# A change to a kernel

A Trainium2 kernel in Tile for eight cores. Each change is traced through the code before it is run; then its result is given, and at the end why.

## The inputs

From the reference program:

~~~python
kernel_name = 'mk_prb_d1_jaxref_r8_5c60a5'
~~~

The reference program's inputs, by name, type and shape, before any split over the cores:

~~~text
L0_attn_x: bfloat16 [16, 256, 128]
L0_attn_Wq: bfloat16 [128, 128]
L0_attn_bq: bfloat16 [128]
L0_attn_Wk: bfloat16 [128, 128]
L0_attn_bk: bfloat16 [128]
L0_attn_Wv: bfloat16 [128, 128]
L0_attn_bv: bfloat16 [128]
L0_attn_Wo: bfloat16 [128, 128]
L0_attn_bo: bfloat16 [128]
L0_attn_R: bfloat16 [8, 8]
L0_ffn_router_w: bfloat16 [8, 128]
L0_ffn_w1: bfloat16 [8, 512, 128]
L0_ffn_b1: bfloat16 [8, 512]
L0_ffn_w2: bfloat16 [8, 128, 512]
L0_ffn_b2: bfloat16 [8, 128]
~~~

## The kernel

This version passes the check below.

~~~python
import math
from concourse import mybir
BF = mybir.dt.bfloat16
F32 = mybir.dt.float32
U32 = mybir.dt.uint32
AF = mybir.ActivationFunctionType
ALU = mybir.AluOpType
AX = mybir.AxisListType
ET = mybir.EngineType
E, NT, C = 8, 4, 128
MESH = ("core_a", "core_b", "hbm")
AG = "R p f -> S p R f"
def input_shard_spec():
    return {
        "L0_attn_x": (MESH, None, None),
        "L0_ffn_w1": (MESH, None, None),
        "L0_ffn_b1": (MESH, None),
        "L0_ffn_w2": (MESH, None, None),
    }
def kernel(tc, ins, outs):
    nc = tc.nc
    with tc.sbuf_pool(name="const", bufs=1) as cp, tc.sbuf_pool(name="work", bufs=1) as wp, \
            tc.sbuf_pool(name="hp", bufs=12) as hp, tc.sbuf_pool(name="tmpp", bufs=3) as tmpp, \
            tc.psum_pool(name="at", bufs=2) as atp, tc.psum_pool(name="hq", bufs=4) as hqp, \
            tc.psum_pool(name="yp", bufs=2) as yp:
        with tc.manual_schedule(engines={ET.PE, ET.Activation, ET.DVE, ET.Pool, ET.SP}):
            body(tc, nc, ins, outs, cp, wp, hp, tmpp, atp, hqp, yp)
def body(tc, nc, ins, outs, cp, wp, hp, tmpp, atp, hqp, yp):
    x = ins["L0_attn_x"]
    W = [ins["L0_attn_W" + s] for s in "qkvo"]
    bq, bk, bv, bo = (ins["L0_attn_b" + s] for s in "qkvo")
    R = ins["L0_attn_R"]
    rw = ins["L0_ffn_router_w"]
    w1, b1, w2, b2 = (ins["L0_ffn_" + s] for s in ("w1", "b1", "w2", "b2"))
    out = outs[0]
    D = C - 1
    x_sb = cp.tile([128, NT, C], BF, name="x_sb")
    w1n = cp.tile([128, 4, C], BF, name="w1n")
    w2n = cp.tile([128, 512], BF, name="w2n")
    wn = cp.tile([128, 4, C], BF, name="wn")
    b1n = cp.tile([128, 4], BF, name="b1n")
    rw_sb = cp.tile([E, C], BF, name="rw_sb")
    w1f = cp.tile([128, 4, C], BF, name="w1f")
    wf = cp.tile([128, 3, C], BF, name="wf")
    bG = cp.tile([128, C], BF, name="bG")
    Rr = cp.tile([8, 8], BF, name="Rr")
    nc.scalar.dma_start(out=w1n[:], in_=w1[0, :, :].rearrange("(p j) c -> p j c", j=4))
    nc.sync.dma_start(out=x_sb[:].rearrange("p (b j) c -> p b j c", b=2), in_=x[:, :, :].rearrange("b (p j) c -> p b j c", j=2))
    nc.scalar.dma_start(out=b1n[:], in_=b1[0, :].rearrange("(p j) -> p j", j=4))
    nc.sync.dma_start(out=w2n[:], in_=w2[0, :, :])
    nc.scalar.dma_start(out=wn[:, 0, :], in_=W[0][:, :])
    nc.sync.dma_start(out=wn[:, 1, :], in_=W[1][:, :])
    nc.sync.dma_start(out=wn[:, 2, :], in_=W[2][:, :])
    nc.scalar.preload_act_table_set("natural_log_exp_and_others")
    nc.sync.dma_start(out=rw_sb[:], in_=rw[:, :])
    nc.sync.dma_start(out=Rr[:], in_=R[:, :])
    nc.sync.dma_start(out=wn[:, 3, :], in_=W[3][:, :])
    ones = cp.tile([128, 128], BF, name="ones")
    nc.vector.memset(ones[:], 1.0)
    ident = cp.tile([128, 128], BF, name="ident")
    nc.gpsimd.affine_select(out=ident[:], in_=ones[:], compare_op=ALU.is_equal, fill=0.0, base=0, pattern=[[-1, 128]], channel_multiplier=1)
    warm = cp.tile([128, 512], BF, name="warm")
    nc.vector.memset(warm[:], 1.0)
    eps = cp.tile([128, 1], F32, name="eps")
    nc.vector.memset(eps[:], 1e-5)
    eps8 = cp.tile([128, 1], F32, name="eps8")
    nc.vector.memset(eps8[:], 1e-8)
    xn = wp.tile([128, NT, C], BF, name="xn")
    nc.vector.memset(xn[:, :, D:C], 1.0)
    gateb = wp.tile([128, NT, C], BF, name="gateb")
    nc.vector.memset(gateb[:], 0.0)
    nc.vector.memset(gateb[:, :, 32:33], 1.0)
    nc.vector.memset(bG[:], 0.0)
    nc.sync.dma_start(out=bG[0:8, :], in_=b2[:, :])
    nc.sync.dma_start(out=bG[32:33, :], in_=bo[:].rearrange("(o c) -> o c", o=1))
    bd = cp.tile([128, 16, 8], BF, name="bd")
    nc.gpsimd.affine_select(out=bd[:], in_=ones[:].rearrange("p (h m) -> p h m", m=8), compare_op=ALU.is_ge, fill=0.0, base=0, pattern=[[-8, 16], [0, 8]], channel_multiplier=1)
    nc.gpsimd.affine_select(out=bd[:], in_=bd[:], compare_op=ALU.is_ge, fill=0.0, base=7, pattern=[[8, 16], [0, 8]], channel_multiplier=-1)
    bdf = bd[:].rearrange("p h m -> p (h m)")
    for k, bb in enumerate((bq, bk, bv)):
        nc.gpsimd.dma_start(out=wf[:, k, D:C], in_=bb[:].rearrange("(p o) -> p o", o=1))
    sel8 = cp.tile([8, 16, 8], BF, name="sel8")
    nc.gpsimd.tensor_copy(sel8[:], ident[0:8, 0:8].rearrange("p (o m) -> p o m", o=1).broadcast_to([8, 16, 8]))
    def warmup(n, cols=512):
        ps = atp.tile([128, 512], F32, name="wps", tag="at")
        for _ in range(n):
            nc.tensor.matmul(ps[:, 0:cols], lhsT=ones[:], rhs=warm[:, 0:cols], start=True, stop=True)
    warmup(5)
    def tr(ps, srcs, at=0):
        for i, s in enumerate(srcs):
            nc.tensor.transpose(ps[:, at + i * 128:at + (i + 1) * 128], s, ident[:])
    def tps(pool, tag):
        return pool.tile([128, 1024], BF, name="tps", tag=tag)
    w1o = wp.tile([128, 512], BF, name="w1o")
    w2o = wp.tile([128, 512], BF, name="w2o")
    w1a = wp.tile([128, E, 512], BF, name="w1a")
    w2a = wp.tile([128, E, 512], BF, name="w2a")
    every = [wp.tile([128, 8, 256], BF, name=f"every{b}") for b in range(2)]
    ps1 = [tps(hqp, "h"), tps(hqp, "h")]
    for k in range(2):
        js = slice(2 * k, 2 * k + 2)
        nc.vector.tensor_tensor(w1f[:, js, 0:D], w1n[:, js, 0:D], w1n[:, js, D:C].broadcast_to([128, 2, D]), ALU.subtract)
        if k == 0:
            nc.vector.tensor_copy(w1f[:, :, D:C], b1n[:].rearrange("p (j o) -> p j o", o=1))
    for k in range(2):
        tr(ps1[k], [w1f[:, 2 * k + j, :] for j in range(2)])
    nc.scalar.copy(w1o[:, 0:256], ps1[0][:, 0:256])
    st = wp.tile([128, NT, 6], F32, name="st")
    mv = wp.tile([128, NT, 2], F32, name="mv")
    lnv = wp.tile([128, NT, 1], F32, name="lnv")
    rstd = wp.tile([128, NT, 1], F32, name="rstd")
    for t in range(NT):
        nc.vector.bn_stats(st[:, t, :], x_sb[:, t, :])
    nc.vector.tensor_copy(w1o[:, 256:512], ps1[1][:, 0:256])
    for t in range(NT):
        nc.vector.bn_aggr(mv[:, t, :], st[:, t, :])
    nc.scalar.activation(lnv[:], mv[:, :, 1:2], AF.Ln, bias=eps[:])
    nc.scalar.activation(rstd[:], lnv[:], AF.Exp, scale=-0.5)
    w2v = w2n[:].rearrange("c (p j) -> c j p", j=4)
    ps2 = tps(hqp, "h")
    tr(ps2, [w2v[:, j, :] for j in range(4)])
    nc.vector.tensor_copy(w2o[:], ps2[:, 0:512])
    xT = wp.tile([128, 512], BF, name="xT")
    xnT = wp.tile([128, 512], BF, name="xnT")
    ps3 = tps(hqp, "h")
    tr(ps3, [x_sb[:, t, :] for t in range(NT)])
    nc.scalar.copy(xT[:], ps3[:, 0:512])
    with tc.collective(replica_groups=[list(range(8))], shared_outs=[w1a[:], w2a[:], every[0][:], every[1][:]], sems=4) as cc:
        for k, (dst, src) in enumerate(((w1a, w1o), (w2a, w2o))):
            inc = cc.remote_dma_broadcast_einops(dst[:], src[:], remote_sem=cc.sems[k], repeat=AG)
            cc.wait_inc(cc.sems[k], inc, acquire=[dst[:]])
        for t in range(NT):
            nc.vector.tensor_scalar(xn[:, t, 0:D], x_sb[:, t, 0:D], mv[:, t, 0:1], rstd[:, t, :], ALU.subtract, ALU.mult)
        nc.vector.tensor_tensor(wf[:, :, 0:D], wn[:, 0:3, 0:D], wn[:, 0:3, D:C].broadcast_to([128, 3, D]), ALU.subtract)
        ps4 = tps(atp, "at")
        tr(ps4, [xn[:, t, :] for t in range(NT)])
        nc.vector.tensor_copy(xnT[:], ps4[:, 0:512])
        wT = cp.tile([128, 520], BF, name="wT")
        ps5 = tps(atp, "at")
        nc.tensor.transpose(ps5[:, 512:520], rw_sb[:], ident[0:8, 0:8])
        tr(ps5, [wn[:, 3, :]], 384)
        tr(ps5, [wf[:, 1, :], wf[:, 0, :], wf[:, 2, :]])
        nc.scalar.copy(wT[:], ps5[:, 0:520])
        wkT, wqT, wvT, woT, rwT = (wT[:, a:b] for a, b in ((0, 128), (128, 256), (256, 384), (384, 512), (512, 520)))
        bdneg = cp.tile([128, 128], BF, name="bdneg")
        nc.gpsimd.tensor_scalar(bdneg[:], bdf, -0.5, None, ALU.mult)
        rr_ps = hqp.tile([128, 512], F32, name="rr_ps", tag="h")
        nc.tensor.matmul(rr_ps[:, 0:8], lhsT=sel8[:].rearrange("p h m -> p (h m)"), rhs=Rr[:], start=True, stop=True)
        rr = cp.tile([128, 8], BF, name="rr")
        nc.vector.tensor_copy(rr[:], rr_ps[:, 0:8])
        bdr = cp.tile([128, 16, 8], BF, name="bdr")
        nc.gpsimd.tensor_mul(bdr[:], bd[:], rr[:].rearrange("p (o m) -> p o m", o=1).broadcast_to([128, 16, 8]))
        bdrf = bdr[:].rearrange("p h m -> p (h m)")
        iota8 = cp.tile([128, NT, 2, E], U32, name="iota8")
        nc.gpsimd.iota(iota8[:].rearrange("p t k e -> p (t k) e"), pattern=[[0, 2 * NT], [1, E]], base=0, channel_multiplier=0)
        isq = 1.0 / math.sqrt(8.0)
        qk = {}
        def proj(nm, wt):
            ps = atp.tile([128, 512], F32, name="ps" + nm, tag="at")
            nc.tensor.matmul(ps[:], lhsT=wt, rhs=xnT[:], start=True, stop=True)
            t1 = wp.tile([128, 512], BF, name="t1" + nm)
            t2 = wp.tile([128, 512], BF, name="t2" + nm)
            nc.vector.tensor_scalar(t1[:], ps[:], isq, None, ALU.mult)
            nc.scalar.activation(t2[:], ps[:], AF.Square, scale=isq)
            qk[nm] = (t1, t2)
        proj("k", wkT)
        proj("q", wqT)
        vv = wp.tile([128, NT, C], BF, name="vv")
        lo = wp.tile([128, NT, E], F32, name="lo")
        lgs = wp.tile([128, NT + 1, E], F32, name="lgs")
        lg = hqp.tile([128, 512], F32, name="lg", tag="h")
        for t in range(NT):
            nc.tensor.matmul(lg[:, t * 8:t * 8 + 8], lhsT=xT[:, t * 128:(t + 1) * 128], rhs=rwT, start=True, stop=True)
        nc.tensor.matmul(lg[:, 32:40], lhsT=ones[:], rhs=rwT, start=True, stop=True)
        nc.vector.tensor_copy(lgs[:].rearrange("p t e -> p (t e)"), lg[:, 0:40])
        vps = hqp.tile([128, 512], F32, name="vps", tag="h")
        for t in range(NT):
            sl = slice(t * 128, (t + 1) * 128)
            nc.tensor.matmul(vps[:, sl], lhsT=xnT[:, sl], rhs=wvT, start=True, stop=True)
        nc.scalar.copy(vv[:].rearrange("p t c -> p (t c)"), vps[:])
        bc = [128, NT, E]
        nc.gpsimd.tensor_tensor(lo[:], lgs[:, NT:NT + 1, :].broadcast_to(bc), mv[:, :, 0:1].broadcast_to(bc), ALU.mult)
        nc.gpsimd.tensor_tensor(lo[:], lgs[:, 0:NT, :], lo[:], ALU.subtract)
        nc.gpsimd.tensor_tensor(lo[:], lo[:], rstd[:].broadcast_to(bc), ALU.mult)
        ak = atp.tile([128, 512], F32, name="ak", tag="at")
        for t in range(NT):
            sl = slice(t * 128, (t + 1) * 128)
            nc.tensor.matmul(ak[:, sl], lhsT=qk["k"][0][:, sl], rhs=bdrf, start=True, stop=False)
            nc.tensor.matmul(ak[:, sl], lhsT=qk["k"][1][:, sl], rhs=bdneg[:], start=False, stop=True)
        kp = wp.tile([128, 512], BF, name="kp")
        nc.scalar.activation(kp[:], ak[:], AF.Exp)
        aq = atp.tile([128, 512], F32, name="aq", tag="at")
        nc.tensor.matmul(aq[:], lhsT=bdrf, rhs=qk["q"][0][:], start=True, stop=False)
        nc.tensor.matmul(aq[:], lhsT=bdneg[:], rhs=qk["q"][1][:], start=False, stop=True)
        qp = wp.tile([128, 512], BF, name="qp")
        nc.scalar.activation(qp[:], aq[:], AF.Exp)
        top = wp.tile([128, NT, 8], F32, name="top")
        tix = wp.tile([128, NT, 8], U32, name="tix")
        for t in range(NT):
            nc.vector.max(top[:, t, :], lo[:, t, :])
        for t in range(NT):
            nc.vector.max_index(tix[:, t, :], top[:, t, :], lo[:, t, :])
        pe_ = wp.tile([128, NT, E], F32, name="pe_")
        nc.gpsimd.tensor_tensor(pe_[:], lo[:], top[:, :, 0:1].broadcast_to(bc), ALU.subtract)
        msk2 = wp.tile([128, NT, 2, E], F32, name="msk2")
        nc.vector.tensor_tensor(msk2[:], iota8[:], tix[:, :, 0:2].rearrange("p t (k o) -> p t k o", o=1).broadcast_to([128, NT, 2, E]), ALU.is_equal)
        msk = wp.tile([128, NT, E], F32, name="msk")
        nc.gpsimd.tensor_tensor(msk[:], msk2[:, :, 0, :], msk2[:, :, 1, :], ALU.add)
        hs, ys = {}, {}
        gate = wp.tile([128, NT, E], F32, name="gate")
        acc = wp.tile([128, NT, C], F32, name="acc")
        mine = wp.tile([128, NT, C], BF, name="mine")
        def hunit(e, t, eng):
            ps = hqp.tile([128, 512], F32, name="hps", tag="h")
            for j in range(4):
                js = slice(j * 128, (j + 1) * 128)
                nc.tensor.matmul(ps[:, js], lhsT=w1a[:, e, js], rhs=xnT[:, t * 128:(t + 1) * 128], start=True, stop=True)
            h = hp.tile([128, 512], BF, name="h", tag="hs")
            if eng == "s":
                nc.scalar.activation(h[:], ps[:], AF.Relu)
            else:
                nc.vector.tensor_scalar(h[:], ps[:], 0.0, None, ALU.max)
            hs[e, t] = h
        def yunit(e, t, y, k):
            h = hs[e, t]
            for j in range(4):
                js = slice(j * 128, (j + 1) * 128)
                nc.tensor.matmul(y[:, k, :], lhsT=h[:, js], rhs=w2a[:, e, js], start=(j == 0), stop=(j == 3))
        units = [(e, t) for b in range(2) for e in range(E) for t in (2 * b, 2 * b + 1)]
        state = {"h": 0, "y": 0}
        def h_next():
            i = state["h"]
            state["h"] += 1
            e, t = units[i]
            hunit(e, t, "v" if i % 8 in (2, 5, 7) else "s")
        def y_next():
            i = state["y"]
            state["y"] += 1
            e, t = units[i]
            b = t // 2
            g, k = divmod(i, 4)
            if k == 0:
                ys[g] = yp.tile([128, 4, C], F32, name="y", tag="y")
            yunit(e, t, ys[g], k)
            ts = slice(2 * b, 2 * b + 2)
            if e >= E - 2:
                dst = mine if e == E - 1 else acc
                nc.vector.scalar_tensor_tensor(dst[:, t, :], ys[g][:, k, :], gate[:, t, e:e + 1], acc[:, t, :], ALU.mult, ALU.add)
            elif k == 3:
                tmp = tmpp.tile([128, 2, 2, C], BF, name="tmp", tag="tmp")
                gb = gate[:, ts, e - 1:e + 1].rearrange("p t e -> p e t").rearrange("p e (t o) -> p e t o", o=1).broadcast_to([128, 2, 2, C])
                nc.vector.tensor_tensor(tmp[:], ys[g][:].rearrange("p (e t) c -> p e t c", e=2), gb, ALU.mult)
                for kk in range(2):
                    nc.gpsimd.tensor_tensor(acc[:, ts, :], acc[:, ts, :], tmp[:, kk, :, :], ALU.add)
            if i % 16 == 15:
                inc = cc.remote_dma_broadcast_einops(every[b][:], mine[:, ts, :].rearrange("p t c -> p (t c)"), remote_sem=cc.sems[2 + b], repeat=AG)
                cc.wait_inc(cc.sems[2 + b], inc, acquire=[every[b][:]])
                nc.sync.dma_start(out=out[:, :, :].rearrange("(r b) (p j) c -> b p r (j c)", b=2, j=2)[b], in_=every[b][:])
        for _ in range(2):
            h_next()
        kvps = atp.tile([128, 512], F32, name="kvps", tag="at")
        for b in range(2):
            for j in range(2):
                t = b * 2 + j
                nc.tensor.matmul(kvps[:, b * 128:(b + 1) * 128], lhsT=kp[:, t * 128:(t + 1) * 128], rhs=vv[:, t, :], start=(j == 0), stop=(j == 1))
        kvb = wp.tile([128, 2, 128], BF, name="kvb")
        nc.vector.tensor_mul(kvb[:], kvps[:, 0:256].rearrange("p (b f) -> p b f", b=2), bdf.rearrange("p (o f) -> p o f", o=1).broadcast_to([128, 2, 128]))
        zps = atp.tile([128, 512], F32, name="zps", tag="at")
        nc.tensor.matmul(zps[:], lhsT=bdf, rhs=qp[:], start=True, stop=True)
        z = wp.tile([128, 512], F32, name="z")
        nc.scalar.activation(pe_[:], pe_[:], AF.Exp)
        nc.scalar.activation(z[:], zps[:], AF.Ln, bias=eps8[:])
        nc.scalar.activation(z[:], z[:], AF.Exp, scale=-1.0)
        ssum = wp.tile([128, NT], F32, name="ssum")
        den = wp.tile([128, NT, 1], F32, name="den")
        denf = den[:].rearrange("p t o -> p (t o)")
        pm = wp.tile([128, NT, E], F32, name="pm")
        nc.gpsimd.tensor_tensor(pm[:], pe_[:], msk[:], ALU.mult)
        nc.vector.reduce_sum(ssum[:], pe_[:], AX.X)
        h_next()
        ops = atp.tile([128, 512], F32, name="ops", tag="at")
        for b in range(2):
            nc.tensor.matmul(ops[:, b * 256:(b + 1) * 256], lhsT=kvb[:, b, :], rhs=qp[:, b * 256:(b + 1) * 256], start=True, stop=True)
        nc.vector.reduce_sum(denf, pm[:], AX.X)
        nc.vector.scalar_tensor_tensor(denf, ssum[:], 1e-9, denf, ALU.mult, ALU.add)
        nc.vector.reciprocal(den[:], den[:])
        nc.gpsimd.tensor_tensor(gate[:], pm[:], den[:].broadcast_to(bc), ALU.mult)
        nc.gpsimd.tensor_copy(gateb[:, :, 0:8], gate[:])
        for _ in range(3):
            h_next()
        oT = wp.tile([128, 512], BF, name="oT")
        nc.vector.tensor_mul(oT[:], ops[:], z[:])
        G = wp.tile([128, 512], BF, name="G")
        ps6 = tps(atp, "at")
        tr(ps6, [gateb[:, t, :] for t in range(NT)])
        nc.vector.tensor_copy(G[:], ps6[:, 0:512])
        for _ in range(2):
            h_next()
        base = atp.tile([128, 512], F32, name="base", tag="at")
        for t in range(NT):
            sl = slice(t * 128, (t + 1) * 128)
            nc.tensor.matmul(base[:, sl], lhsT=G[:, sl], rhs=bG[:], start=True, stop=False)
            nc.tensor.matmul(base[:, sl], lhsT=oT[:, sl], rhs=woT, start=False, stop=True)
        nc.vector.tensor_tensor(acc[:], base[:].rearrange("p (t c) -> p t c", t=NT), x_sb[:], ALU.add)
        for i in range(32):
            y_next()
            lag = state["h"] - state["y"]
            n = 2 if lag > 4 and i % 3 == 0 else 1
            if state["h"] < 32 and lag <= 8:
                h_next()
~~~

## The check

Each version is built for the chip and then run in the instruction-level simulator with its race detector on. The run must end, and the outputs must be finite and agree with the reference within bounds. A version can fail by a data race, a semaphore race, a deadlock, NaN or inf, wrong values, a read of memory that it has not written, or a refusal by the build. The simulator fills memory that was never written with NaN and refuses most reads of bytes that still belong to an earlier tile. Tile gives a tile its slot at its first write; tiles of one tag take their slots in the order in which the code first writes them, while other ready work may be reordered; a deadlock over slots is found when the kernel is built. The race detector takes semaphore waits and drains, with what follows from them, as order. Queue order serves between TensorE's matmuls and transposes, except in the row-tile case below; on another engine it does not order a compute instruction's write after an earlier compute instruction's read, whatever the distance. It also counts as data races, when nothing orders them, two engines on one PSUM bank and 32-partition quadrant, reads included; two matmuls from different row tiles of one tiling mode into one bank and quadrant; and two Pool instructions in which different Q7 cores both read or both write the same 16 partitions, the cores being counted from each operand's start partition. A wait on an engine's compute instruction covers its earlier compute instructions. Most reads of SBUF or PSUM bytes last written under another tensor's name are refused, padding included.

## Change 1, to the kernel above

~~~diff
--- before.py
+++ after.py
@@ -20,7 +20,7 @@
 def kernel(tc, ins, outs):
     nc = tc.nc
     with tc.sbuf_pool(name="const", bufs=1) as cp, tc.sbuf_pool(name="work", bufs=1) as wp, \
-            tc.sbuf_pool(name="hp", bufs=12) as hp, tc.sbuf_pool(name="tmpp", bufs=3) as tmpp, \
+            tc.sbuf_pool(name="hp", bufs=14) as hp, tc.sbuf_pool(name="tmpp", bufs=3) as tmpp, \
             tc.psum_pool(name="at", bufs=2) as atp, tc.psum_pool(name="hq", bufs=4) as hqp, \
             tc.psum_pool(name="yp", bufs=2) as yp:
         with tc.manual_schedule(engines={ET.PE, ET.Activation, ET.DVE, ET.Pool, ET.SP}):
@@ -34,6 +34,7 @@
     w1, b1, w2, b2 = (ins["L0_ffn_" + s] for s in ("w1", "b1", "w2", "b2"))
     out = outs[0]
     D = C - 1
+    nc.scalar.preload_act_table_set("natural_log_exp_and_others")
     x_sb = cp.tile([128, NT, C], BF, name="x_sb")
     w1n = cp.tile([128, 4, C], BF, name="w1n")
     w2n = cp.tile([128, 512], BF, name="w2n")
@@ -43,17 +44,16 @@
     w1f = cp.tile([128, 4, C], BF, name="w1f")
     wf = cp.tile([128, 3, C], BF, name="wf")
     bG = cp.tile([128, C], BF, name="bG")
-    Rr = cp.tile([8, 8], BF, name="Rr")
+    rr = cp.tile([128, 8], BF, name="rr")
     nc.scalar.dma_start(out=w1n[:], in_=w1[0, :, :].rearrange("(p j) c -> p j c", j=4))
     nc.sync.dma_start(out=x_sb[:].rearrange("p (b j) c -> p b j c", b=2), in_=x[:, :, :].rearrange("b (p j) c -> p b j c", j=2))
     nc.scalar.dma_start(out=b1n[:], in_=b1[0, :].rearrange("(p j) -> p j", j=4))
-    nc.sync.dma_start(out=w2n[:], in_=w2[0, :, :])
-    nc.scalar.dma_start(out=wn[:, 0, :], in_=W[0][:, :])
-    nc.sync.dma_start(out=wn[:, 1, :], in_=W[1][:, :])
+    nc.sync.dma_start(out=wn[:, 0, :], in_=W[0][:, :])
+    nc.scalar.dma_start(out=wn[:, 1, :], in_=W[1][:, :])
     nc.sync.dma_start(out=wn[:, 2, :], in_=W[2][:, :])
-    nc.scalar.preload_act_table_set("natural_log_exp_and_others")
+    nc.scalar.dma_start(out=w2n[:], in_=w2[0, :, :])
     nc.sync.dma_start(out=rw_sb[:], in_=rw[:, :])
-    nc.sync.dma_start(out=Rr[:], in_=R[:, :])
+    nc.sync.dma_start(out=rr[:], in_=R[:, :].rearrange("(o d) m -> o d m", o=1).broadcast_to([16, 8, 8]))
     nc.sync.dma_start(out=wn[:, 3, :], in_=W[3][:, :])
     ones = cp.tile([128, 128], BF, name="ones")
     nc.vector.memset(ones[:], 1.0)
@@ -61,8 +61,6 @@
     nc.gpsimd.affine_select(out=ident[:], in_=ones[:], compare_op=ALU.is_equal, fill=0.0, base=0, pattern=[[-1, 128]], channel_multiplier=1)
     warm = cp.tile([128, 512], BF, name="warm")
     nc.vector.memset(warm[:], 1.0)
-    eps = cp.tile([128, 1], F32, name="eps")
-    nc.vector.memset(eps[:], 1e-5)
     eps8 = cp.tile([128, 1], F32, name="eps8")
     nc.vector.memset(eps8[:], 1e-8)
     xn = wp.tile([128, NT, C], BF, name="xn")
@@ -79,119 +77,120 @@
     bdf = bd[:].rearrange("p h m -> p (h m)")
     for k, bb in enumerate((bq, bk, bv)):
         nc.gpsimd.dma_start(out=wf[:, k, D:C], in_=bb[:].rearrange("(p o) -> p o", o=1))
-    sel8 = cp.tile([8, 16, 8], BF, name="sel8")
-    nc.gpsimd.tensor_copy(sel8[:], ident[0:8, 0:8].rearrange("p (o m) -> p o m", o=1).broadcast_to([8, 16, 8]))
+    bdneg = cp.tile([128, 128], BF, name="bdneg")
+    nc.vector.tensor_scalar(bdneg[:], bdf, -0.5, None, ALU.mult)
     def warmup(n, cols=512):
         ps = atp.tile([128, 512], F32, name="wps", tag="at")
         for _ in range(n):
             nc.tensor.matmul(ps[:, 0:cols], lhsT=ones[:], rhs=warm[:, 0:cols], start=True, stop=True)
-    warmup(5)
+    warmup(4)
     def tr(ps, srcs, at=0):
         for i, s in enumerate(srcs):
             nc.tensor.transpose(ps[:, at + i * 128:at + (i + 1) * 128], s, ident[:])
     def tps(pool, tag):
         return pool.tile([128, 1024], BF, name="tps", tag=tag)
+    xT = wp.tile([128, 512], BF, name="xT")
+    xnT = wp.tile([128, 512], BF, name="xnT")
+    psx = tps(hqp, "h")
+    tr(psx, [x_sb[:, t, :] for t in range(NT)])
+    st = wp.tile([128, NT, 6], F32, name="st")
+    mv = wp.tile([128, NT, 2], F32, name="mv")
+    rstd = wp.tile([128, NT, 1], F32, name="rstd")
+    nmr = wp.tile([128, NT, 1], F32, name="nmr")
+    for t in range(2):
+        nc.vector.bn_stats(st[:, t, :], x_sb[:, t, :])
     w1o = wp.tile([128, 512], BF, name="w1o")
     w2o = wp.tile([128, 512], BF, name="w2o")
     w1a = wp.tile([128, E, 512], BF, name="w1a")
     w2a = wp.tile([128, E, 512], BF, name="w2a")
-    every = [wp.tile([128, 8, 256], BF, name=f"every{b}") for b in range(2)]
+    every0 = wp.tile([128, 8, 256], BF, name="every0")
+    every2 = wp.tile([128, 8, 128], BF, name="every2")
+    every3 = wp.tile([128, 8, 128], BF, name="every3")
+    nc.vector.tensor_tensor(w1f[:, 0:2, 0:D], w1n[:, 0:2, D:C].broadcast_to([128, 2, D]), w1n[:, 0:2, 0:D], ALU.subtract)
+    nc.vector.tensor_scalar(w1f[:, :, D:C], b1n[:].rearrange("p (j o) -> p j o", o=1), -1.0, None, ALU.mult)
+    for j in (2, 3):
+        nc.scalar.activation(w1f[:, j, 0:D], w1n[:, j, 0:D], AF.Identity, bias=w1n[:, j, D:C], scale=-1.0)
     ps1 = [tps(hqp, "h"), tps(hqp, "h")]
     for k in range(2):
-        js = slice(2 * k, 2 * k + 2)
-        nc.vector.tensor_tensor(w1f[:, js, 0:D], w1n[:, js, 0:D], w1n[:, js, D:C].broadcast_to([128, 2, D]), ALU.subtract)
-        if k == 0:
-            nc.vector.tensor_copy(w1f[:, :, D:C], b1n[:].rearrange("p (j o) -> p j o", o=1))
-    for k in range(2):
         tr(ps1[k], [w1f[:, 2 * k + j, :] for j in range(2)])
-    nc.scalar.copy(w1o[:, 0:256], ps1[0][:, 0:256])
-    st = wp.tile([128, NT, 6], F32, name="st")
-    mv = wp.tile([128, NT, 2], F32, name="mv")
-    lnv = wp.tile([128, NT, 1], F32, name="lnv")
-    rstd = wp.tile([128, NT, 1], F32, name="rstd")
-    for t in range(NT):
+        nc.scalar.copy(w1o[:, k * 256:(k + 1) * 256], ps1[k][:, 0:256])
+    for t in range(2, 4):
         nc.vector.bn_stats(st[:, t, :], x_sb[:, t, :])
-    nc.vector.tensor_copy(w1o[:, 256:512], ps1[1][:, 0:256])
     for t in range(NT):
         nc.vector.bn_aggr(mv[:, t, :], st[:, t, :])
-    nc.scalar.activation(lnv[:], mv[:, :, 1:2], AF.Ln, bias=eps[:])
-    nc.scalar.activation(rstd[:], lnv[:], AF.Exp, scale=-0.5)
-    w2v = w2n[:].rearrange("c (p j) -> c j p", j=4)
-    ps2 = tps(hqp, "h")
-    tr(ps2, [w2v[:, j, :] for j in range(4)])
-    nc.vector.tensor_copy(w2o[:], ps2[:, 0:512])
-    xT = wp.tile([128, 512], BF, name="xT")
-    xnT = wp.tile([128, 512], BF, name="xnT")
-    ps3 = tps(hqp, "h")
-    tr(ps3, [x_sb[:, t, :] for t in range(NT)])
-    nc.scalar.copy(xT[:], ps3[:, 0:512])
-    with tc.collective(replica_groups=[list(range(8))], shared_outs=[w1a[:], w2a[:], every[0][:], every[1][:]], sems=4) as cc:
-        for k, (dst, src) in enumerate(((w1a, w1o), (w2a, w2o))):
-            inc = cc.remote_dma_broadcast_einops(dst[:], src[:], remote_sem=cc.sems[k], repeat=AG)
-            cc.wait_inc(cc.sems[k], inc, acquire=[dst[:]])
-        for t in range(NT):
+    nc.gpsimd.tensor_scalar(rstd[:], mv[:, :, 1:2], 1e-5, -0.5, ALU.add, ALU.pow)
+    nc.gpsimd.scalar_tensor_tensor(nmr[:], mv[:, :, 0:1], -1.0, rstd[:], ALU.mult, ALU.mult)
+    nc.scalar.copy(xT[:], psx[:, 0:512])
+    with tc.collective(replica_groups=[list(range(8))], shared_outs=[w1a[:], w2a[:], every0[:], every2[:], every3[:]], sems=5) as cc:
+        def gather(k, dst, src):
+            inc = cc.remote_dma_broadcast_einops(dst, src, remote_sem=cc.sems[k], repeat=AG)
+            cc.wait_inc(cc.sems[k], inc, acquire=[dst])
+        gather(0, w1a[:], w1o[:])
+        nc.vector.tensor_tensor(wf[:, :, 0:D], wn[:, 0:3, 0:D], wn[:, 0:3, D:C].broadcast_to([128, 3, D]), ALU.subtract)
+        bdr = cp.tile([128, 16, 8], BF, name="bdr")
+        nc.gpsimd.tensor_mul(bdr[:], bd[:], rr[:].rearrange("p (o m) -> p o m", o=1).broadcast_to([128, 16, 8]))
+        bdrf = bdr[:].rearrange("p h m -> p (h m)")
+        for t in range(2):
             nc.vector.tensor_scalar(xn[:, t, 0:D], x_sb[:, t, 0:D], mv[:, t, 0:1], rstd[:, t, :], ALU.subtract, ALU.mult)
-        nc.vector.tensor_tensor(wf[:, :, 0:D], wn[:, 0:3, 0:D], wn[:, 0:3, D:C].broadcast_to([128, 3, D]), ALU.subtract)
+        for t in range(2, 4):
+            nc.scalar.activation(xn[:, t, 0:D], x_sb[:, t, 0:D], AF.Identity, bias=nmr[:, t, :], scale=rstd[:, t, :])
+        wT = cp.tile([128, 520], BF, name="wT")
+        ps5 = tps(atp, "at")
+        nc.tensor.transpose(ps5[:, 512:520], rw_sb[:], ident[0:8, 0:8])
+        tr(ps5, [wf[:, 1, :], wf[:, 0, :], wf[:, 2, :], wn[:, 3, :]])
+        nc.vector.tensor_copy(wT[:], ps5[:, 0:520])
+        wkT, wqT, wvT, woT, rwT = (wT[:, a:b] for a, b in ((0, 128), (128, 256), (256, 384), (384, 512), (512, 520)))
+        isq = 1.0 / math.sqrt(8.0)
+        wR = cp.tile([128, 2, 128], BF, name="wR")
+        wrp = hqp.tile([128, 512], F32, name="wrp", tag="h")
+        for k in range(2):
+            nc.tensor.matmul(wrp[:, k * 128:(k + 1) * 128], lhsT=wf[:, k, :], rhs=bdrf, start=True, stop=True)
         ps4 = tps(atp, "at")
         tr(ps4, [xn[:, t, :] for t in range(NT)])
         nc.vector.tensor_copy(xnT[:], ps4[:, 0:512])
-        wT = cp.tile([128, 520], BF, name="wT")
-        ps5 = tps(atp, "at")
-        nc.tensor.transpose(ps5[:, 512:520], rw_sb[:], ident[0:8, 0:8])
-        tr(ps5, [wn[:, 3, :]], 384)
-        tr(ps5, [wf[:, 1, :], wf[:, 0, :], wf[:, 2, :]])
-        nc.scalar.copy(wT[:], ps5[:, 0:520])
-        wkT, wqT, wvT, woT, rwT = (wT[:, a:b] for a, b in ((0, 128), (128, 256), (256, 384), (384, 512), (512, 520)))
-        bdneg = cp.tile([128, 128], BF, name="bdneg")
-        nc.gpsimd.tensor_scalar(bdneg[:], bdf, -0.5, None, ALU.mult)
-        rr_ps = hqp.tile([128, 512], F32, name="rr_ps", tag="h")
-        nc.tensor.matmul(rr_ps[:, 0:8], lhsT=sel8[:].rearrange("p h m -> p (h m)"), rhs=Rr[:], start=True, stop=True)
-        rr = cp.tile([128, 8], BF, name="rr")
-        nc.vector.tensor_copy(rr[:], rr_ps[:, 0:8])
-        bdr = cp.tile([128, 16, 8], BF, name="bdr")
-        nc.gpsimd.tensor_mul(bdr[:], bd[:], rr[:].rearrange("p (o m) -> p o m", o=1).broadcast_to([128, 16, 8]))
-        bdrf = bdr[:].rearrange("p h m -> p (h m)")
-        iota8 = cp.tile([128, NT, 2, E], U32, name="iota8")
-        nc.gpsimd.iota(iota8[:].rearrange("p t k e -> p (t k) e"), pattern=[[0, 2 * NT], [1, E]], base=0, channel_multiplier=0)
-        isq = 1.0 / math.sqrt(8.0)
-        qk = {}
-        def proj(nm, wt):
-            ps = atp.tile([128, 512], F32, name="ps" + nm, tag="at")
-            nc.tensor.matmul(ps[:], lhsT=wt, rhs=xnT[:], start=True, stop=True)
-            t1 = wp.tile([128, 512], BF, name="t1" + nm)
-            t2 = wp.tile([128, 512], BF, name="t2" + nm)
-            nc.vector.tensor_scalar(t1[:], ps[:], isq, None, ALU.mult)
-            nc.scalar.activation(t2[:], ps[:], AF.Square, scale=isq)
-            qk[nm] = (t1, t2)
-        proj("k", wkT)
-        proj("q", wqT)
-        vv = wp.tile([128, NT, C], BF, name="vv")
-        lo = wp.tile([128, NT, E], F32, name="lo")
+        nc.vector.tensor_scalar(wR[:].rearrange("p a b -> p (a b)"), wrp[:, 0:256], isq, None, ALU.mult)
         lgs = wp.tile([128, NT + 1, E], F32, name="lgs")
         lg = hqp.tile([128, 512], F32, name="lg", tag="h")
         for t in range(NT):
             nc.tensor.matmul(lg[:, t * 8:t * 8 + 8], lhsT=xT[:, t * 128:(t + 1) * 128], rhs=rwT, start=True, stop=True)
         nc.tensor.matmul(lg[:, 32:40], lhsT=ones[:], rhs=rwT, start=True, stop=True)
         nc.vector.tensor_copy(lgs[:].rearrange("p t e -> p (t e)"), lg[:, 0:40])
+        def square(nm, wt):
+            ps = atp.tile([128, 512], F32, name="ps" + nm, tag="at")
+            nc.tensor.matmul(ps[:], lhsT=wt, rhs=xnT[:], start=True, stop=True)
+            t2 = wp.tile([128, 512], BF, name="t2" + nm)
+            nc.scalar.activation(t2[:], ps[:], AF.Square, scale=isq)
+            return t2
+        t2k = square("k", wkT)
+        t2q = square("q", wqT)
+        vv = wp.tile([128, NT, C], BF, name="vv")
         vps = hqp.tile([128, 512], F32, name="vps", tag="h")
         for t in range(NT):
             sl = slice(t * 128, (t + 1) * 128)
             nc.tensor.matmul(vps[:, sl], lhsT=xnT[:, sl], rhs=wvT, start=True, stop=True)
-        nc.scalar.copy(vv[:].rearrange("p t c -> p (t c)"), vps[:])
+        nc.vector.tensor_copy(vv[:].rearrange("p t c -> p (t c)"), vps[:])
+        w2v = w2n[:].rearrange("c (p j) -> c j p", j=4)
+        ps2 = tps(hqp, "h")
+        tr(ps2, [w2v[:, j, :] for j in range(4)])
+        nc.vector.tensor_copy(w2o[:], ps2[:, 0:512])
+        gather(1, w2a[:], w2o[:])
         bc = [128, NT, E]
+        lo = wp.tile([128, NT, E], F32, name="lo")
         nc.gpsimd.tensor_tensor(lo[:], lgs[:, NT:NT + 1, :].broadcast_to(bc), mv[:, :, 0:1].broadcast_to(bc), ALU.mult)
         nc.gpsimd.tensor_tensor(lo[:], lgs[:, 0:NT, :], lo[:], ALU.subtract)
         nc.gpsimd.tensor_tensor(lo[:], lo[:], rstd[:].broadcast_to(bc), ALU.mult)
+        iota8 = cp.tile([128, NT, 2, E], U32, name="iota8")
+        nc.gpsimd.iota(iota8[:].rearrange("p t k e -> p (t k) e"), pattern=[[0, 2 * NT], [1, E]], base=0, channel_multiplier=0)
         ak = atp.tile([128, 512], F32, name="ak", tag="at")
         for t in range(NT):
             sl = slice(t * 128, (t + 1) * 128)
-            nc.tensor.matmul(ak[:, sl], lhsT=qk["k"][0][:, sl], rhs=bdrf, start=True, stop=False)
-            nc.tensor.matmul(ak[:, sl], lhsT=qk["k"][1][:, sl], rhs=bdneg[:], start=False, stop=True)
+            nc.tensor.matmul(ak[:, sl], lhsT=xnT[:, sl], rhs=wR[:, 1, :], start=True, stop=False)
+            nc.tensor.matmul(ak[:, sl], lhsT=t2k[:, sl], rhs=bdneg[:], start=False, stop=True)
         kp = wp.tile([128, 512], BF, name="kp")
         nc.scalar.activation(kp[:], ak[:], AF.Exp)
         aq = atp.tile([128, 512], F32, name="aq", tag="at")
-        nc.tensor.matmul(aq[:], lhsT=bdrf, rhs=qk["q"][0][:], start=True, stop=False)
-        nc.tensor.matmul(aq[:], lhsT=bdneg[:], rhs=qk["q"][1][:], start=False, stop=True)
+        nc.tensor.matmul(aq[:], lhsT=wR[:, 0, :], rhs=xnT[:], start=True, stop=False)
+        nc.tensor.matmul(aq[:], lhsT=bdneg[:], rhs=t2q[:], start=False, stop=True)
         qp = wp.tile([128, 512], BF, name="qp")
         nc.scalar.activation(qp[:], aq[:], AF.Exp)
         top = wp.tile([128, NT, 8], F32, name="top")
@@ -217,47 +216,60 @@
                 nc.tensor.matmul(ps[:, js], lhsT=w1a[:, e, js], rhs=xnT[:, t * 128:(t + 1) * 128], start=True, stop=True)
             h = hp.tile([128, 512], BF, name="h", tag="hs")
             if eng == "s":
-                nc.scalar.activation(h[:], ps[:], AF.Relu)
+                nc.scalar.activation(h[:], ps[:], AF.Relu, scale=-1.0)
             else:
-                nc.vector.tensor_scalar(h[:], ps[:], 0.0, None, ALU.max)
+                nc.vector.tensor_scalar(h[:], ps[:], -1.0, 0.0, ALU.mult, ALU.max)
             hs[e, t] = h
-        def yunit(e, t, y, k):
-            h = hs[e, t]
-            for j in range(4):
-                js = slice(j * 128, (j + 1) * 128)
-                nc.tensor.matmul(y[:, k, :], lhsT=h[:, js], rhs=w2a[:, e, js], start=(j == 0), stop=(j == 3))
-        units = [(e, t) for b in range(2) for e in range(E) for t in (2 * b, 2 * b + 1)]
+        units = [(e, t) for e in range(E) for t in (0, 1)] + [(e, 2) for e in range(E)] + [(e, 3) for e in range(E)]
         state = {"h": 0, "y": 0}
-        def h_next():
+        def h_next(eng=None):
             i = state["h"]
             state["h"] += 1
             e, t = units[i]
-            hunit(e, t, "v" if i % 8 in (2, 5, 7) else "s")
+            hunit(e, t, eng or ("v" if i % 8 in ((2, 5, 7) if i < 24 else (2, 5)) else "s"))
         def y_next():
             i = state["y"]
             state["y"] += 1
             e, t = units[i]
-            b = t // 2
+            single = i >= 24
             g, k = divmod(i, 4)
+            if single:
+                g, k = i, 0
             if k == 0:
                 ys[g] = yp.tile([128, 4, C], F32, name="y", tag="y")
-            yunit(e, t, ys[g], k)
-            ts = slice(2 * b, 2 * b + 2)
-            if e >= E - 2:
+            y, h = ys[g], hs[e, t]
+            for j in range(4):
+                js = slice(j * 128, (j + 1) * 128)
+                nc.tensor.matmul(y[:, k, :], lhsT=h[:, js], rhs=w2a[:, e, js], start=(j == 0), stop=(j == 3))
+            if single:
                 dst = mine if e == E - 1 else acc
-                nc.vector.scalar_tensor_tensor(dst[:, t, :], ys[g][:, k, :], gate[:, t, e:e + 1], acc[:, t, :], ALU.mult, ALU.add)
+                nc.vector.scalar_tensor_tensor(dst[:, t, :], y[:, k, :], gate[:, t, e:e + 1], acc[:, t, :], ALU.mult, ALU.add)
             elif k == 3:
-                tmp = tmpp.tile([128, 2, 2, C], BF, name="tmp", tag="tmp")
-                gb = gate[:, ts, e - 1:e + 1].rearrange("p t e -> p e t").rearrange("p e (t o) -> p e t o", o=1).broadcast_to([128, 2, 2, C])
-                nc.vector.tensor_tensor(tmp[:], ys[g][:].rearrange("p (e t) c -> p e t c", e=2), gb, ALU.mult)
-                for kk in range(2):
-                    nc.gpsimd.tensor_tensor(acc[:, ts, :], acc[:, ts, :], tmp[:, kk, :, :], ALU.add)
-            if i % 16 == 15:
-                inc = cc.remote_dma_broadcast_einops(every[b][:], mine[:, ts, :].rearrange("p t c -> p (t c)"), remote_sem=cc.sems[2 + b], repeat=AG)
-                cc.wait_inc(cc.sems[2 + b], inc, acquire=[every[b][:]])
-                nc.sync.dma_start(out=out[:, :, :].rearrange("(r b) (p j) c -> b p r (j c)", b=2, j=2)[b], in_=every[b][:])
-        for _ in range(2):
-            h_next()
+                tmp = tmpp.tile([128, 4, C], BF, name="tmp", tag="tmp")
+                if t < 2:
+                    gb = gate[:, 0:2, e - 1:e + 1].rearrange("p t e -> p e t").rearrange("p e (t o) -> p e t o", o=1).broadcast_to([128, 2, 2, C])
+                    nc.vector.tensor_tensor(tmp[:].rearrange("p (e t) c -> p e t c", e=2), y[:].rearrange("p (e t) c -> p e t c", e=2), gb, ALU.mult)
+                    nc.gpsimd.tensor_tensor(acc[:, 0:2, :], acc[:, 0:2, :], tmp[:, 0:2, :], ALU.add)
+                    dst = mine if e == E - 1 else acc
+                    nc.gpsimd.tensor_tensor(dst[:, 0:2, :], acc[:, 0:2, :], tmp[:, 2:4, :], ALU.add)
+                else:
+                    gb = gate[:, t, e - 3:e + 1].rearrange("p (e o) -> p e o", o=1).broadcast_to([128, 4, C])
+                    nc.vector.tensor_tensor(tmp[:], y[:], gb, ALU.mult)
+                    for kk in range(4):
+                        dst = mine if e == E - 1 and kk == 3 else acc
+                        nc.gpsimd.tensor_tensor(dst[:, t, :], acc[:, t, :], tmp[:, kk, :], ALU.add)
+            o5 = out[:, :, :].rearrange("(r b) (p j) c -> b j p r c", b=2, j=2)
+            if i == 15:
+                gather(2, every0[:], mine[:, 0:2, :].rearrange("p t c -> p (t c)"))
+                nc.sync.dma_start(out=out[:, :, :].rearrange("(r b) (p j) c -> b p r (j c)", b=2, j=2)[0], in_=every0[:])
+            elif i == 23:
+                gather(3, every2[:], mine[:, 2, :])
+                nc.sync.dma_start(out=o5[1, 0], in_=every2[:])
+            elif i == 31:
+                gather(4, every3[:], mine[:, 3, :])
+                nc.sync.dma_start(out=o5[1, 1], in_=every3[:])
+        h_next("v")
+        h_next("v")
         kvps = atp.tile([128, 512], F32, name="kvps", tag="at")
         for b in range(2):
             for j in range(2):
@@ -268,43 +280,47 @@
         zps = atp.tile([128, 512], F32, name="zps", tag="at")
         nc.tensor.matmul(zps[:], lhsT=bdf, rhs=qp[:], start=True, stop=True)
         z = wp.tile([128, 512], F32, name="z")
-        nc.scalar.activation(pe_[:], pe_[:], AF.Exp)
         nc.scalar.activation(z[:], zps[:], AF.Ln, bias=eps8[:])
         nc.scalar.activation(z[:], z[:], AF.Exp, scale=-1.0)
+        nc.scalar.activation(pe_[:], pe_[:], AF.Exp)
         ssum = wp.tile([128, NT], F32, name="ssum")
         den = wp.tile([128, NT, 1], F32, name="den")
         denf = den[:].rearrange("p t o -> p (t o)")
         pm = wp.tile([128, NT, E], F32, name="pm")
         nc.gpsimd.tensor_tensor(pm[:], pe_[:], msk[:], ALU.mult)
-        nc.vector.reduce_sum(ssum[:], pe_[:], AX.X)
-        h_next()
+        h_next("v")
         ops = atp.tile([128, 512], F32, name="ops", tag="at")
         for b in range(2):
             nc.tensor.matmul(ops[:, b * 256:(b + 1) * 256], lhsT=kvb[:, b, :], rhs=qp[:, b * 256:(b + 1) * 256], start=True, stop=True)
+        nc.vector.reduce_sum(ssum[:], pe_[:], AX.X)
         nc.vector.reduce_sum(denf, pm[:], AX.X)
         nc.vector.scalar_tensor_tensor(denf, ssum[:], 1e-9, denf, ALU.mult, ALU.add)
         nc.vector.reciprocal(den[:], den[:])
         nc.gpsimd.tensor_tensor(gate[:], pm[:], den[:].broadcast_to(bc), ALU.mult)
         nc.gpsimd.tensor_copy(gateb[:, :, 0:8], gate[:])
-        for _ in range(3):
-            h_next()
+        h_next("s")
+        h_next("s")
         oT = wp.tile([128, 512], BF, name="oT")
         nc.vector.tensor_mul(oT[:], ops[:], z[:])
+        h_next("s")
         G = wp.tile([128, 512], BF, name="G")
         ps6 = tps(atp, "at")
         tr(ps6, [gateb[:, t, :] for t in range(NT)])
         nc.vector.tensor_copy(G[:], ps6[:, 0:512])
-        for _ in range(2):
-            h_next()
+        h_next("s")
+        y_next()
+        h_next("s")
+        y_next()
         base = atp.tile([128, 512], F32, name="base", tag="at")
         for t in range(NT):
             sl = slice(t * 128, (t + 1) * 128)
             nc.tensor.matmul(base[:, sl], lhsT=G[:, sl], rhs=bG[:], start=True, stop=False)
             nc.tensor.matmul(base[:, sl], lhsT=oT[:, sl], rhs=woT, start=False, stop=True)
         nc.vector.tensor_tensor(acc[:], base[:].rearrange("p (t c) -> p t c", t=NT), x_sb[:], ALU.add)
-        for i in range(32):
-            y_next()
-            lag = state["h"] - state["y"]
-            n = 2 if lag > 4 and i % 3 == 0 else 1
-            if state["h"] < 32 and lag <= 8:
+        while state["y"] < 32:
+            if state["h"] < 32:
                 h_next()
+            if state["h"] - state["y"] > 4 or state["h"] == 32:
+                y_next()
+                if state["h"] - state["y"] > 5:
+                    y_next()
~~~

### Trace

1. Hunks in order.
 - `hp` goes from 12 to 14 bufs. The table preload moves to the top.
 - `Rr` goes; `rr` [128, 8] is filled by a DMA with source `broadcast_to([16, 8, 8])`. The Q, K and w2 loads change queue.
 - `eps`, `sel8` and `rr_ps` go. `bdneg` moves to VectorE; `warmup(4)`.
 - `psx` (tag "h") comes first. w1 is folded negated, partly on ScalarE. `rstd` and `nmr` come from Pool.
 - `every0`, `every2` and `every3` replace two tiles; `sems=5`; the w2 gather comes later.
 - `wR` (via `wrp`, tag "h") replaces the `t1` operands. Half of `xn` is made on ScalarE.
 - Relu undoes the sign. `units`, `y_next`, the output stores and the tail loop are rewritten.

2. Sign of w1. `w1f[:, 0:2, 0:D]` is `w1n[..D:C] - w1n[..0:D]`, the negative of the former. For j = 2, 3 `AF.Identity` with `scale=-1.0` and the bias `w1n[:, j, D:C]` gives the same. The bias column is `b1n * -1.0`. The columns of the three writers are disjoint and together cover [128, 4, 128]. The PSUM result is −h; `AF.Relu, scale=-1.0` and `-1.0, 0.0, ALU.mult, ALU.max` both give max(h, 0). Values agree.

3. Normalisation. Pool computes `(var + 1e-5) ** -0.5`, then `(mean * -1) * rstd`, each [128, 4, 1] fp32 in SBUF. For t = 2, 3 ScalarE computes `x*rstd + nmr`, which equals `(x - mean)*rstd`. The ones column of `xn` is still set by `nc.vector.memset(xn[:, :, D:C], 1.0)`. The Trainium skill's ScalarE page gives [128, 1] pointer scale and bias, and lists cheap functions such as identity in every table set, so the preloaded set serves. It does not say whether Pool accepts `pow`; nothing printed denies it.

4. Does `wR` reproduce the projection? `matmul(lhsT=wf[:, k, :], rhs=bdrf)` gives wfᵀ·bdr, indexed by input channel and feature. With `isq`, `lhsT=wR[:, 0, :], rhs=xnT` is bdrᵀ·(isq·wf·xn), the old aq. For K, `lhsT=xnT[:, sl], rhs=wR[:, 1, :]` is its transposed twin; index 1 is `W[1]`. `wf` column D comes from the earlier Pool DMAs, the rest from the subtract placed before. Every byte has a writer.

5. The `rr` load. Destination row p = 16-group·8 + d receives R[d, :], so `rr[p, m] = R[p % 8, m]`, exactly what the `sel8` matmul made. The destination is written as [128, 8], the source as [16, 8, 8]; both hold 1024 elements, in the same order. Would the builder refuse unequal ranks? No printed line settles it; the other DMA operands here have equal shapes. The repeated step-0 dimension is on the source, which the Trainium skill's DMA page permits ("A source may repeat"). This stays an open risk for the build.

6. PSUM tag "h", four slots: psx, ps1[0], ps1[1] and wrp take them first, then lg, vps, ps2 and the first hps. lg reads what `nc.scalar.copy(xT...)` writes, ahead of anything that needs lg. The slots of lg, vps and ps2 come free with the `w1o` copies and the `xT` copy; that of hps with the `wR` scaling. No reader stands behind its own waiter.

7. Tag "at", two slots: wps 0, ps5 1, ps4 0, psk 1, psq 0, ak 1, aq 0, kvps 1, zps 0, then ops, ps6 and base. psk needs the `wT` copy; psq the `xnT` copy; ak the k square; aq the q square; ops and ps6, between them, the `kvb` multiply and the Ln of zps; base the `oT` multiply. Each stands earlier in its own queue, and none depends on a later tile. The total is 2 + 4 + 2 = 8 banks.

8. Is `y_next` before `base` a read of unwritten `acc`? The two early calls are i = 0, 1, k = 0, 1; only matmuls into `y` run. The first use of `acc` is at i = 3, inside the loop, after `acc` is written from `base`. Closed.

9. Loop counts. Before the loop eight h units and two y units exist: lag 6. First trip: h = 9, lag 7, y = 3, lag 6 > 5, y = 4, lag 5. Next: h = 10, lag 6, y = 5, lag 5; it holds there. At h = 32 the rest drains one y a trip or more, ending at 32. From lag 5, y falls to lag 4 at once and never below zero; `state["y"] > 32` is ruled out because the second call needs lag > 5. When h is 32 and y 27, lag 5 takes one y per trip. Live h tiles stay below 10 of 14.

10. Indices of units. i = 3: e = 1, t = 1, gate 0:2, tile order (e t) as the matmuls wrote it. i = 15: e = 7, the second add writes `mine[:, 0:2]`. i = 19: e = 3, t = 2, gate 0:4. i = 23: e = 7, kk = 3 writes `mine[:, 2]`. i = 24..31: t = 3, keys g = 24..31 do not collide with 0..5; e = 7 writes `mine[:, 3]`. The tile y fills 2048 bytes, and VectorE reads it at k = 3 or after the single unit. Each `acc` slice receives every expert once.

11. Outputs. Token row is p·2 + j of batch 2r + b, and x was loaded with t = 2b + j, so t = 2 is `o5[1, 0]` and t = 3 is `o5[1, 1]`; shapes [128, 8, 128] agree with `every2` and `every3`. The three stores touch disjoint rows.

12. Collective semaphores: k = 0..4, one per gather, `sems=5`; each destination has its own semaphore and its own `acquire`. gather(1) reads `w2o` after its copy; `w2a` is read only by y matmuls after it. Nothing w2o needs waits on w2a, so no core waits on itself.

13. Engine order of the rest. `bdneg` on VectorE needs Pool's `bd`, which needs the earlier `ones` memset: no cycle. Pool in-place chains on `acc` all start at partition 0, so each core keeps its own 16 partitions, and Tile's waits order them against VectorE.

14. No certain fault was found. The riskiest new access is the `rr` load with unequal ranks; equal element counts and order make its values right, while its acceptance by the builder, and Pool's `pow`, remain the doubt. The forecast is a pass, with a build refusal as the alternative.

Verdict before the run: it passes the check (chance of passing: 75 in 100).

### Result

The version was refused by the build.

~~~text
AssertionError: tensor_scalar on nc.gpsimd: op0=add and op1=pow must each be one of bypass, add, subtract, mult, max, min, is_equal, is_gt, is_ge, is_le, is_lt, the Pool engine's TENSOR_SCALAR op set (neuron-cc: NCC_IXCG966 "Instruction engine check failed (Pool)"; a bit-vector op pair is a Vector-engine-only form there, NCC_IBIR766). not_equal and the bit-vector ops run on nc.vector.tensor_scalar; divide, pow, mod and abs_max on neither engine's tensor_scalar
~~~

## Trying a fix

The message names `tensor_scalar` on `nc.gpsimd` with op0=add and op1=pow. Only the change's `rstd` line has that pair: `1e-5, -0.5, ALU.add, ALU.pow`. The Pool set in the message holds add but not pow, and the message adds that pow runs on neither engine's `tensor_scalar`, so moving the line to VectorE would not help. Steps 3 and 14 left pow as a doubt. A repair must supply (var + 1e-5) ** -0.5 by other means: Ln with bias 1e-5, then Exp with scale -0.5, as the first kernel did, both in the preloaded set. The first kernel's form takes that bias from the `eps` tile, which the change removed. No other printed line uses pow. The next line is the only `scalar_tensor_tensor` on Pool; the message does not judge it, but it moves to VectorE, where the passing kernel already uses that instruction.

~~~diff
--- before.py
+++ after.py
@@ -62,4 +62,6 @@
     warm = cp.tile([128, 512], BF, name="warm")
     nc.vector.memset(warm[:], 1.0)
+    eps = cp.tile([128, 1], F32, name="eps")
+    nc.vector.memset(eps[:], 1e-5)
     eps8 = cp.tile([128, 1], F32, name="eps8")
     nc.vector.memset(eps8[:], 1e-8)
@@ -119,6 +121,7 @@
     for t in range(NT):
         nc.vector.bn_aggr(mv[:, t, :], st[:, t, :])
-    nc.gpsimd.tensor_scalar(rstd[:], mv[:, :, 1:2], 1e-5, -0.5, ALU.add, ALU.pow)
-    nc.gpsimd.scalar_tensor_tensor(nmr[:], mv[:, :, 0:1], -1.0, rstd[:], ALU.mult, ALU.mult)
+    nc.scalar.activation(rstd[:], mv[:, :, 1:2], AF.Ln, bias=eps[:])
+    nc.scalar.activation(rstd[:], rstd[:], AF.Exp, scale=-0.5)
+    nc.vector.scalar_tensor_tensor(nmr[:], mv[:, :, 0:1], -1.0, rstd[:], ALU.mult, ALU.mult)
     nc.scalar.copy(xT[:], psx[:, 0:512])
     with tc.collective(replica_groups=[list(range(8))], shared_outs=[w1a[:], w2a[:], every0[:], every2[:], every3[:]], sems=5) as cc:
~~~

No pow remains, and Ln and Exp give the same `rstd`. The in-place Exp repeats the form used on `z`. VectorE now waits for ScalarE at `nmr`; ScalarE waits there for `bn_aggr` and the `w1o` path, whose VectorE work is all earlier on VectorE, so there is no cycle. `eps` adds 32 bytes a partition, padding included. The `rr` load was traced before the refusal, which eases that doubt. The rewritten gathers, stores and the many later lines were never reached and could hide a second fault. Chance of passing: 77 in 100.

The patched version passed the check.

The run confirms that with `AF.Ln` and `AF.Exp` for `rstd` the whole change passes the check; the patched version was not run on a chip. The patch cures the refusal. It gives up computing `rstd` and `nmr` on Pool: two activations return to ScalarE before the `xT` copy, and VectorE waits for them at `nmr`. No run tested the move of `nmr` alone, so its need is not proven. The addition of 1e-5 could instead have stayed on Pool.

## Why change 1 failed

The deciding rule comes from the build's message: each op of a Pool `tensor_scalar` must belong to that engine's set for this instruction. The assertion fires when the instruction is built, before any schedule, semaphore or value matters. Before the change the kernel was protected because `rstd` came from ScalarE, and its only Pool `tensor_scalar`, the one for `bdneg`, used `mult` alone.

On a chip. The build refuses this version, so no program exists and nothing reaches a chip.

The trace in hindsight. Step 3 went wrong. It reached the right line and closed it with "nothing printed denies it". That rests on the absence of a rule, although the pairing of engine and op was new: no line of the earlier kernel used `ALU.pow`. The detour through Ln and Exp was a hint that the short form needed proof.

Step 3 also passed Pool's `scalar_tensor_tensor` without asking whether that engine takes the form. The patched version has it on VectorE, so its legality on Pool was not run.

Step 14 ranked the `rr` load of step 5 as the riskiest access and `pow` beside it. The patched version keeps that load unchanged and passes, so the unequal ranks were accepted. The recounts of PSUM slots in step 7 and of `h` and `y` units and gathers in steps 9, 10 and 12 hold.

To carry over. When a change moves arithmetic into a Pool `tensor_scalar`, check each op against that engine's set for that instruction form: `pow` is refused in `tensor_scalar` on both Pool and VectorE, so a reciprocal square root needs another route, such as Ln and Exp on ScalarE.
